# A change to a kernel

A Trainium2 kernel in raw Bass for eight cores. Each change is traced through the code before it is run; then its result is given, and at the end why.

## The inputs

From the reference program:

~~~python
kernel_name = 'mk_early_fusion_d2_tok_img768_r4_0912c6'
~~~

The reference program's inputs, by name, type and shape, before any split over the cores:

~~~text
x: float32 [32, 3, 64, 64]
txt: float32 [32, 77, 192]
L0_tok_W: float32 [192, 768]
L0_tok_b: float32 [192]
L0_attn_qkv_weight: float32 [576, 192]
L0_attn_qkv_bias: float32 [576]
L0_attn_proj_weight: float32 [192, 192]
L0_attn_proj_bias: float32 [192]
L0_ffn_gate_w: float32 [8, 192]
L0_ffn_shared_gate: float32 [2, 768, 192]
L0_ffn_shared_up: float32 [2, 768, 192]
L0_ffn_shared_down: float32 [2, 192, 768]
L0_ffn_routed_gate: float32 [8, 768, 192]
L0_ffn_routed_up: float32 [8, 768, 192]
L0_ffn_routed_down: float32 [8, 192, 768]
L1_attn_W_in: float32 [192, 1548]
L1_attn_conv_w: float32 [4, 1548]
L1_attn_theta_raw: float32 [1, 1, 12, 64, 1]
L1_attn_w_int_raw: float32 [1, 1, 6, 2, 64, 1]
L1_attn_decay_slopes: float32 [12]
L1_attn_score_scale: float32 [12]
L1_attn_score_bias: float32 [12]
L1_attn_phase_scale: float32 [12]
L1_attn_gated_norm_weight: float32 [1536]
L1_attn_W_readout: float32 [12, 128, 384]
L1_attn_W_gate: float32 [192, 1536]
L1_attn_W_out: float32 [2304, 192]
L1_ffn_ln1_g: float32 [192]
L1_ffn_ln1_b: float32 [192]
L1_ffn_qkv_w: float32 [576, 192]
L1_ffn_proj_w: float32 [192, 192]
L1_ffn_proj_b: float32 [192]
L1_ffn_ln2_g: float32 [192]
L1_ffn_ln2_b: float32 [192]
L1_ffn_gate_w: float32 [8, 192]
L1_ffn_gate_b: float32 [8]
L1_ffn_w1: float32 [8, 768, 192]
L1_ffn_b1: float32 [8, 768]
L1_ffn_w2: float32 [8, 192, 768]
L1_ffn_b2: float32 [8, 192]
~~~

## The kernel

This version passes the check below. Parts that the changes do not touch are left out, as marked.

~~~python
from contextlib import ExitStack, contextmanager
import numpy as np
import concourse.bass as bass
from concourse import mybir
F32 = mybir.dt.float32
BF16 = mybir.dt.bfloat16
I32 = mybir.dt.int32
ALU = mybir.AluOpType
ACT = mybir.ActivationFunctionType
X = mybir.AxisListType.X
NCORES = 8
BALL, NP_, NTXT, D = 32, 16, 77, 192
B = BALL // NCORES
L = NP_ + NTXT
T = B * L
TP = 124
TPG = 3
SPG = 4
GT = TP * TPG
G = T // GT
NTILE = T // TP
D1 = D - 128
KP = 768
HEADS, HD = 12, 16
HID, NE = 768, 8
IC = HID // 128
assert GT == SPG * L and G * GT == T and G == 1
class Core:
    def __init__(self, nc, ctx):
        self.nc = nc
        self.cleared = []
# ... lines 32 to 38 stand in the diff
        self.eps5 = self.sb(ctx, "eps5", [128, 1])
        self.eps6 = self.sb(ctx, "eps6", [128, 1])
        self.kbd = self.sb(ctx, "kbd", [128, HEADS // 4, SPG, 4, L])
        self.vo = self.sb(ctx, "vo", [L, SPG, HEADS, HD + 1])
        self.PS = ctx.enter_context(nc.psum_tensor("PS", [128, 8, 512], F32))
    def sb(self, ctx, name, shape, dt=F32):
        return ctx.enter_context(self.nc.sbuf_tensor(name, shape, dt))
# ... lines 46 to 58 left out
TTP = BALL * NTXT // NTT
# ... lines 60 to 62 left out
    at = first
# ... lines 64 to 67 left out
def embed(k, a, loads, mw):
    nc = k.nc
    KC = KP // 128
    with k.phase() as ctx:
# ... lines 72 to 82 left out
        consts = k.sem(ctx, "em_consts")
# ... lines 84 to 97 left out
        with nc.Block() as block:
# ... lines 99 to 118 left out
            def _(po):
                po.memset(k.kbd[:, :, :, :, :], 0.0)
                for u in range(SPG):
                    po.memset(k.vo[:, u, :, HD:HD + 1], 1.0)
            @block.vector
            def _(v):
# ... lines 125 to 130 stand in the diff
                    for x in tiles:
                        if x < NTT:
                            v.wait_ge(text_in[g], 16)
# ... lines 134 to 140 left out
                    v.reciprocal(rs[0:p, cols], sd[0:p, cols]).then_inc(rs_ready, 1)
# ... lines 142 to 144 left out
                    for x in tiles:
                        v.tensor_scalar(tok[0:p, x, :], tok[0:p, x, :], mv[0:p, x, 0:1], rs[0:p, x:x + 1],
                                        ALU.subtract, ALU.mult).then_inc(normed, 1)
                    v.wait_ge(normed, tiles[-1] + 1)
                    v.tensor_reduce(am[0:p, g, :], tok[0:p, cols, :].rearrange("p t d -> p d t"), X, ALU.max,
                                    apply_absolute_value=True).then_inc(am_ready, 1)
# ... lines 151 to 154 left out
            def _(pe):
                pe.wait_ge(patches_in, 64)
                pe.wait_ge(consts, 3)
                for m in range(NPT):
# ... lines 159 to 161 left out
                    pe.matmul(k.PS[:, m, 0:D], k.ones_row[:, :], bp[:, :], start=False, stop=True).then_inc(mm, 1)
                for q, (_, p) in enumerate(groups):
                    pe.wait_ge(am_ready, q + 1)
                    pe.transpose(k.PS[:, 4, q * TTP:q * TTP + p], am[0:p, q, 0:128], k.ident[0:p, 0:p])
                    ins = pe.transpose(k.PS[0:D1, 5, q * TTP:q * TTP + p], am[0:p, q, 128:D], k.ident[0:p, 0:p])
                ins.then_inc(turned, 1)
            @block.scalar
            def _(act):
                setup_scalar(act)
                def root(g):
                    tiles, p = groups[g]
                    cols = slice(tiles[0], tiles[-1] + 1)
                    act.wait_ge(aggr, tiles[-1] + 1)
                    act.activation(sd[0:p, cols], mv[0:p, cols, 1], ACT.Sqrt, bias=k.eps5[0:p, :]).then_inc(sd_ready, 1)
                act.preload_act_table(ACT.Sqrt)
                act.wait_ge(consts, 3)
                root(0)
                for m in range(NPT):
                    act.wait_ge(mm, m + 1)
                    act.activation(tok[:, NTT + m, :], k.PS[:, m, 0:D], ACT.Copy).then_inc(ev, 1)
# ... lines 182 to 184 left out
def layernorm(k, tag, src, keep=None, gain=None, loads=None, add=None):
    nc = k.nc
    with k.phase() as ctx:
# ... lines 188 to 201 left out
        with nc.Block() as block:
            @block.sync
            def _(sp):
                if gain:
                    for n, ap in enumerate(gain):
                        sp.dma_start(gb[0:128, n:n + 1], ap[0:128, :]).then_inc(gb_in, 16)
                        sp.dma_start(gb[0:D1, n + 2:n + 3], ap[128:D, :]).then_inc(gb_in, 16)
# ... lines 209 to 215 left out
            def _(v):
                for t in range(NTILE):
                    v.bn_stats(st[:, t * 6:(t + 1) * 6], src[:, t * D:(t + 1) * D]).then_inc(stats, 1)
# ... lines 219 to 224 left out
                for t in range(NTILE):
                    dst = xt[:, t, :] if keep is None else keep[:, t * D:(t + 1) * D]
                    v.tensor_scalar(dst, src[:, t * D:(t + 1) * D], mv[:, t * 2:t * 2 + 1],
                                    rs[:, t:t + 1], ALU.subtract, ALU.mult).then_inc(xt_ready, 1)
            @block.tensor
            def _(pe):
                if keep is not None:
                    return
                for j in range(NTILE):
                    pe.wait_ge(xt_ready, j + 1)
                    pe.transpose(k.PS[:, 0, j * TP:(j + 1) * TP], xt[:, j, 0:128], k.ident[0:TP, 0:TP])
                    ins = pe.transpose(k.PS[0:D1, 1, j * TP:(j + 1) * TP], xt[:, j, 128:D], k.ident[0:TP, 0:TP])
                ins.then_inc(turned, 1)
            @block.scalar
            def _(act):
                act.wait_ge(aggr, NTILE)
                act.activation(sd[:, :], mv[:, :].rearrange("p (t s) -> p t s", s=2)[:, :, 1], ACT.Sqrt,
                               bias=k.eps5[0:TP, :]).then_inc(sd_ready, 1)
                if keep is not None:
                    return
                if gain:
# ... lines 246 to 271 stand in the diff
            sp.dma_start(dst, src).then_inc(self.w_in, 16)
def attention(k, tag, resid, aw, smooth=False, sync_work=None, pool_work=None, vector_work=None):
    nc = k.nc
    NC = HEADS // 4
    NU = SPG * NC
    WQK = 2 * NC * 128
    WC = WQK + D
# ... lines 279 to 285 stand in the diff
        PT = k.sb(ctx, tag + "PT", [L, RING, 4, L])
        mx = k.sb(ctx, tag + "mx", [L, RING, 4])
# ... lines 288 to 299 stand in the diff
            if count > 0:
                e.wait_ge(s[sem], count)
        def ready(e):
            e.wait_ge(aw.w_in, 16 * len(aw.loads))
            if smooth:
                e.wait_ge(s["smoothed"], 4)
        def scores_of(n):
            return k.PS[0:L, SB[n % len(SB)], 0:4 * L].rearrange("p (j l) -> p j l", j=4)
        def values_of(u):
            return k.PS[0:L, OB[u // 2], (u % 2) * D:(u % 2 + 1) * D]
        def result_of(u):
            return k.PS[0:L, OB[u % 2], 0:HEADS * VA]
        with nc.Block() as block:
            @block.sync
            def _(sp):
                if sync_work:
# ... lines 316 to 329 stand in the diff
                    v.wait_ge(s["smooth_sum"], 2)
                    for c, n in enumerate((128, D1)):
                        v.scalar_tensor_tensor(sm[0:n, 8 + c:9 + c], sm[0:n, 4 + c:5 + c], 0.35, sm[0:n, 6 + c:7 + c],
                                               ALU.mult, ALU.add).then_inc(s["smooth_sum"], 1)
                    v.wait_ge(s["smooth_exp"], 2)
                    for c, n in enumerate((128, D1)):
                        v.tensor_scalar(sm[0:n, 10 + c:11 + c], sm[0:n, 10 + c:11 + c], 4.0 / 3.0, None, ALU.mult).then_inc(s["smooth_cs"], 1)
                    v.wait_ge(s["smooth_cs"], 2)
                    for c, n in enumerate((128, D1)):
                        v.tensor_scalar(sm[0:n, 12 + c:13 + c].bitcast(I32), sm[0:n, 10 + c:11 + c].bitcast(I32),
                                        -8388608, None, ALU.bitwise_and).then_inc(s["smooth_cs"], 1)
                    v.wait_ge(s["smooth_cs"], 4)
                    for c, n in enumerate((128, D1)):
# ... lines 343 to 360 stand in the diff
                    v.wait_ge(s["s_mm"], n + 1)
                    v.tensor_reduce(mx[:, h, :], scores_of(n), X, ALU.max).then_inc(s["mx_ready"], 1)
                    v.wait_ge(s["mx_ready"], n + 1)
                    after(v, "p_turned", n - RING + 1)
                    v.tensor_tensor(P[:, h, :, :], scores_of(n), mx[:, h, :].unsqueeze(2).to_broadcast([L, 4, L]),
                                    ALU.subtract).then_inc(s["s_free"], 1)
                def keep_v(u):
                    v.wait_ge(s["v_mm"], 2 * (u // 2 + 1))
                    v.tensor_copy(vo[:, u, :, 0:HD], values_of(u).rearrange("p (h d) -> p h d", d=HD)).then_inc(s["v_ev"], 1)
                def normalise(u):
                    h = u % 2
                    v.wait_ge(s["o_mm"], NC * (u + 1))
# ... lines 373 to 376 left out
                    v.tensor_tensor(o[:, h, :, :], oo[:, :, 0:HD], rz[:, h, :].unsqueeze(2).to_broadcast([L, HEADS, HD]),
                                    ALU.mult).then_inc(s["o_ready"], 1)
# ... lines 379 to 389 left out
                for j in range(TPG):
                    v.wait_ge(s["y_mm"], j + 1)
# ... lines 392 to 394 left out
            def _(act):
                if smooth:
                    act.wait_ge(s["smooth_max"], 2)
                    for c, n in enumerate((128, D1)):
                        for q, src in ((0, k.gmax), (2, sm[:, 2:4])):
                            act.activation(sm[0:n, 4 + q + c:5 + q + c], src[0:n, c:c + 1], ACT.Ln).then_inc(s["smooth_ln"], 1)
                    act.wait_ge(s["smooth_sum"], 4)
                    for c, n in enumerate((128, D1)):
                        act.activation(sm[0:n, 10 + c:11 + c], sm[0:n, 8 + c:9 + c], ACT.Exp).then_inc(s["smooth_exp"], 1)
                ready(act)
# ... lines 405 to 424 stand in the diff
                    p = P[:, n % RING, :, :]
                    act.activation(p, p, ACT.Exp, scale=float(HD) ** -0.5).then_inc(s["p_ready"], 1)
                def turned_p(n):
                    act.wait_ge(s["p_turned"], n + 1)
                    after(act, "o_mm", n - RING + 1)
                    act.activation(PT[:, n % RING, :, :], k.PS[0:L, TB[n % 2], 0:4 * L].rearrange("p (j l) -> p j l", j=4),
                                   ACT.Copy).then_inc(s["pt_ready"], 1)
# ... lines 432 to 438 stand in the diff
                for n in range(NU):
                    exps(n)
                    if n >= 1:
                        turned_p(n - 1)
                    if n >= 6 and n % NC == 0:
                        turned_out(n // NC - 2)
# ... lines 445 to 448 left out
            def _(pe):
                ready(pe)
                def q_or_k(half, c):
                    wc = slice((half * NC + c) * 128, (half * NC + c + 1) * 128)
                    y = k.PS[:, (SB, KB)[half][c], 0:GT]
                    pe.matmul(y, w0[:, wc], k.x0[:, :], start=True, stop=False)
                    pe.matmul(y, w1[:, wc], k.x1[:, :], start=False, stop=True).then_inc(s[("q_mm", "k_mm")[half]], 1)
# ... lines 456 to 465 stand in the diff
                        pe.wait_ge(s["q_ev"], min(n + 1, NC))
                        pe.wait_ge(s["k_ev_a"], c + 1)
                        pe.wait_ge(s["k_ev_v"], c + 1)
                    after(pe, "s_free", n - len(SB) + 1)
                    pe.matmul(k.PS[0:L, SB[n % len(SB)], 0:4 * L], qT[:, c, u * L:(u + 1) * L], kbd[:, c, u, :, :],
                              start=True, stop=True).then_inc(s["s_mm"], 1)
                def turn(n):
# ... lines 473 to 477 left out
                    for j in range(4):
                        ins = pe.transpose(k.PS[0:L, TB[n % 2], j * L:(j + 1) * L], P[:, n % RING, j, :], k.ident[0:L, 0:L])
                    ins.then_inc(s["p_turned"], 1)
                def weigh(n):
# ... lines 482 to 485 left out
                    for j in range(4):
                        hd = 4 * c + j
                        ins = pe.matmul(result_of(u)[:, hd * VA:(hd + 1) * VA], PT[:, n % RING, j, :], vo[:, u, hd, :],
                                        start=True, stop=True)
                    ins.then_inc(s["o_mm"], 1)
                def turn_o(u):
# ... lines 492 to 495 left out
                    pe.transpose(k.PS[0:D1, TO, L:2 * L], oc[:, 128:D], k.ident[0:L, 0:L]).then_inc(s["o_turned"], 1)
# ... lines 497 to 501 left out
                for n in range(NC):
                    scores(n)
                for n in range(NU):
                    if n + 3 < NU:
                        scores(n + 3)
                    turn(n)
                    if n >= 1:
# ... lines 509 to 527 stand in the diff
                project(2)
SLOTS = 3
class ExpertBuffers:
    def __init__(self, k, ctx, tag, up, down, n_up, gate, gate_b=None):
        self.up, self.down, self.n_up = up, down, n_up
        self.xh = k.sb(ctx, tag + "xh", [128, T], BF16)
        self.xl = k.sb(ctx, tag + "xl", [128, T], BF16)
        self.xr = k.sb(ctx, tag + "xr", [128, T], BF16)
        self.f0 = k.sb(ctx, tag + "f0", [128, SLOTS, n_up])
        self.f1 = k.sb(ctx, tag + "f1", [128, SLOTS, n_up])
        self.fd = k.sb(ctx, tag + "fd", [128, SLOTS, IC * D])
        self.ul, self.rl = (k.sb(ctx, tag + n, [128, SLOTS, n_up], BF16) for n in ("ul", "rl"))
        self.dl = k.sb(ctx, tag + "dl", [128, SLOTS, IC * D], BF16)
        self.w_in = [nc_sem(k, tag + f"w_in{h}") for h in range(SLOTS)]
        self.up_low = nc_sem(k, tag + "up_low")
        self.down_low = nc_sem(k, tag + "down_low")
        self.gate, self.gate_b = gate, gate_b
        self.g0 = k.sb(ctx, tag + "g0", [128, NE])
        self.g1 = k.sb(ctx, tag + "g1", [D1, NE])
        self.gbias = k.sb(ctx, tag + "gbias", [TP, NE])
        self.gate_in = nc_sem(k, tag + "gate_in")
        self.n_gate = 2 + (gate_b is not None)
    def load_gate(self, sp):
        sp.dma_start(self.g0[:, :], self.gate[0:128, :]).then_inc(self.gate_in, 16)
        sp.dma_start(self.g1[:, :], self.gate[128:D, :]).then_inc(self.gate_in, 16)
# ... lines 553 to 555 left out
    def load(self, sp, e):
        h = e % SLOTS
        for dst, src in ((self.f0[:, h, :], self.up[e, 0:128, :]),
# ... lines 559 to 562 left out
            sp.dma_start(dst, src).then_inc(self.w_in[h], 16)
    def high(self, full, h, cols):
        return full[:, h, cols].bitcast(BF16)[:, 1::2]
    def low_up(self, po, e):
# ... lines 567 to 570 left out
        po.tensor_tensor(self.rl[:, h, :], self.f1[:, h, :], self.high(self.f1, h, every), ALU.subtract).then_inc(self.up_low, 1)
# ... lines 572 to 574 left out
    def low_down(self, v, e):
        h = e % SLOTS
        v.wait_ge(self.w_in[h], 16 * self.N_LOADS * (e // SLOTS + 1))
        v.tensor_tensor(self.dl[:, h, :], self.fd[:, h, :], self.high(self.fd, h, slice(0, IC * D)), ALU.subtract).then_inc(self.down_low, 1)
def nc_sem(k, name):
    return k.nc.alloc_semaphore(name)
class Router:
    def __init__(self, k, ctx, tag, cw, on_softmax, eb, b2=None, n_cols=NE):
        self.k, self.cw, self.on_softmax, self.eb, self.b2 = k, cw, on_softmax, eb, b2
        self.cwv = cw[:, :].rearrange("p (t e) -> p t e", e=n_cols)
        self.n_cols = n_cols
        self.lg, self.pr, self.key, self.cand, self.oh1, self.oh2, self.rank = (
            k.sb(ctx, tag + n, [TP, NTILE, NE]) for n in ("lg", "pr", "key", "cand", "oh1", "oh2", "rank"))
        self.r1 = k.sb(ctx, tag + "r1", [TP, 8, NTILE])
        self.l_mm = k.sem(ctx, tag + "l_mm")
        self.l_ready = k.sem(ctx, tag + "l_ready")
        self.shifted = k.sem(ctx, tag + "shifted")
        self.exp_ready = k.sem(ctx, tag + "exp_ready")
        self.step = k.sem(ctx, tag + "step")
        self.x_high = k.sem(ctx, tag + "x_high")
        self.x_low = k.sem(ctx, tag + "x_low")
        self.done = 0
        if b2 is not None:
            self.b2s = k.sb(ctx, tag + "b2s", [NTILE * NE, NTILE, D])
            self.cwT = k.sb(ctx, tag + "cwT", [NTILE * NE, TP])
            self.b2_in = k.sem(ctx, tag + "b2_in")
            self.cw_ready = k.sem(ctx, tag + "cw_ready")
            self.cw_turned = k.sem(ctx, tag + "cw_turned")
            self.cwT_ready = k.sem(ctx, tag + "cwT_ready")
            self.b_mm = k.sem(ctx, tag + "b_mm")
            self.b_added = k.sem(ctx, tag + "b_added")
# ... lines 606 to 608 left out
    def load(self, sp):
        if self.b2 is not None:
            sp.dma_start(self.b2s[:, :, :], self.b2).then_inc(self.b2_in, 16)
    def logits(self, pe):
        k, eb = self.k, self.eb
        pe.wait_ge(eb.gate_in, 16 * eb.n_gate)
        for t in range(NTILE):
# ... lines 616 to 622 stand in the diff
        pe.transpose(self.k.PS[0:NTILE * NE, self.BANK, 0:TP], self.cw[:, :],
                     self.k.ident[0:TP, 0:TP]).then_inc(self.cw_turned, 1)
    def biases(self, pe, t):
        if t == 0:
            pe.wait_ge(self.b2_in, 16)
            pe.wait_ge(self.cwT_ready, 1)
        else:
            pe.wait_ge(self.b_added, t)
        pe.matmul(self.k.PS[0:TP, self.BANK, 0:D], self.cwT[:, :], self.b2s[:, t, :], start=True, stop=True).then_inc(self.b_mm, 1)
# ... lines 632 to 638 stand in the diff
                       ACT.Copy).then_inc(self.l_ready, 1)
        act.wait_ge(self.shifted, 1)
        act.activation(self.pr[:, :, :], self.pr[:, :, :], ACT.Exp).then_inc(self.exp_ready, 1)
    def turned_weights(self, act):
        act.wait_ge(self.cw_turned, 1)
        act.activation(self.cwT[:, :], self.k.PS[0:NTILE * NE, self.BANK, 0:TP], ACT.Copy).then_inc(self.cwT_ready, 1)
    def after(self, v, ins):
        self.done += 1
        ins.then_inc(self.step, 1)
        v.wait_ge(self.step, self.done)
    def shift(self, v):
        k, eb, lg = self.k, self.eb, self.lg
        for e in range(NE):
            ins = v.memset(self.rank[:, :, e], float(NE - e))
        self.after(v, ins)
        if self.n_cols > NE:
# ... lines 655 to 661 stand in the diff
            self.after(v, v.tensor_tensor(lg[:, :, :], lg[:, :, :], eb.gbias[:, :].unsqueeze(1).to_broadcast([TP, NTILE, NE]), ALU.add))
        self.after(v, v.tensor_reduce(self.r1[:, 0, :], lg[:, :, :], X, ALU.max))
        v.tensor_tensor(self.pr[:, :, :], lg[:, :, :], self.over(0), ALU.subtract).then_inc(self.shifted, 1)
# ... lines 665 to 670 left out
    def best(self, v, n):
        cand, oh = self.cand, (self.oh1, self.oh2)[n]
        src = self.pr if self.on_softmax else self.lg
        if n == 1:
            self.after(v, v.scalar_tensor_tensor(self.key[:, :, :], self.oh1[:, :, :], -1e30, src[:, :, :], ALU.mult, ALU.add))
            src = self.key
# ... lines 677 to 692 left out
    def add_biases(self, v, t):
        v.wait_ge(self.b_mm, t + 1)
        r = self.k.H[:, t * D:(t + 1) * D]
        v.tensor_tensor(r, self.k.PS[0:TP, self.BANK, 0:D], r, ALU.add).then_inc(self.b_added, 1)
def experts(k, tag, cw, n_exp, eb, gated, on_softmax, b1=None, b2=None, sync_more=None, pool_more=None):
# ... lines 698 to 700 left out
    NB = 3
    NCW = cw.shape[1] // NTILE
    assert IC % 2 == 0 and IC % NB == 0
    with k.phase() as ctx:
        xh, xl, xr, f0, f1, fd, ul, rl, dl = eb.xh, eb.xl, eb.xr, eb.f0, eb.f1, eb.fd, eb.ul, eb.rl, eb.dl
# ... lines 706 to 722 left out
        with nc.Block() as block:
# ... lines 724 to 740 left out
            def _(pe):
                def first(e, c):
                    n = e * IC + c
                    h = e % SLOTS
                    if n == 0:
                        pe.wait_ge(router.x_high, 2)
                        pe.wait_ge(router.x_low, 2)
                    if c == 0:
                        pe.wait_ge(eb.w_in[h], 16 * eb.N_LOADS * (e // SLOTS + 1))
                        pe.wait_ge(eb.up_low, e + 1)
                    after(pe, hf_ready, n - 1)
                    for q in range(NQ):
# ... lines 753 to 759 left out
                        ins = pe.matmul(y, rl[:, h, w], xr[:, :], start=False, stop=True)
                    ins.then_inc(up_mm, 1)
                def second(e, c):
# ... lines 763 to 765 left out
                    if c == 0:
                        pe.wait_ge(eb.down_low, e + 1)
                    w = slice(c * D, (c + 1) * D)
                    dh = eb.high(fd, h, w)
                    for j in range(TPG):
# ... lines 771 to 776 left out
                        ins = pe.matmul(y, lo[:, c % NB, t], dh, start=False, stop=(c == IC - 1))
                    ins.then_inc(down_mm, 1)
# ... lines 779 to 792 left out
            def _(act):
# ... lines 794 to 797 left out
                for e in range(n_exp):
                    for c in range(IC):
# ... lines 800 to 805 left out
                        else:
                            after(act, lo_ready, n - 1)
                            act.activation(hf[:, c % 2, :], k.PS[:, bank, 0:GT], ACT.Gelu,
                                           bias=b1s[:, e * IC + c:e * IC + c + 1]).then_inc(hf_ready, 1)
# ... lines 810 to 813 left out
                        act.activation(hi[:, c % NB, :], hf[:, c % 2, :], ACT.Copy).then_inc(hi_ready, 1)
            @block.vector
            def _(v):
                def add(e):
# ... lines 818 to 820 left out
                    for j in range(TPG):
                        r = k.H[:, j * D:(j + 1) * D]
                        v.scalar_tensor_tensor(r, k.PS[0:TP, 4 + j, 0:D], cw[:, j * NCW + e:j * NCW + e + 1], r,
                                               ALU.mult, ALU.add).then_inc(y_added, 1)
                router.shift(v)
                for e in range(n_exp):
                    for c in range(IC):
                        n = e * IC + c
                        if gated:
                            v.wait_ge(act_ready, n + 1)
                            after(v, lo_ready, n - 1)
                            v.tensor_tensor(hf[:, c % 2, :], sg[:, c % 2, :], k.PS[:, 2 * (c % 2) + 1, 0:GT],
                                            ALU.mult).then_inc(hf_ready, 1)
# ... lines 834 to 842 left out
                        if b2 is not None and e == 1 and c >= IC - NTILE:
                            v.wait_ge(y_added, TPG)
# ... lines 845 to 847 left out
                        v.tensor_tensor(lo[:, c % NB, :], hf[:, c % 2, :], hi[:, c % NB, :], ALU.subtract).then_inc(lo_ready, 1)
# ... lines 849 to 851 left out
KH, KQ, HH = 12, 6, 64
NKC = KH // 2
NQC = KQ // 2
NZ = 1 + NKC + 2 * NQC
KS = 4
# ... lines 857 to 860 left out
assert len(KV_AT) == NKC == 6 and len(Q_AT) == NQC and NZ == 13
def heads_of(c):
    return 4 * (c // 2) + c % 2, 4 * (c // 2) + 2 + c % 2
PART = 32
class MixerWeights:
# ... lines 866 to 874 stand in the diff
        self.par = sb("par", [128, 4, NKC])
        self.nw = sb("nw", [128, KH])
        self.hp = sb("hp", [KH, 8])
        self.tw = sb("tw", [KH, GT])
        self.mask = sb("mask", [128, GT])
        self.mean = sb("mean", [128, 128])
        self.halfpi = sb("halfpi", [128, 1])
        self.sel = sb("sel", [3 * PART, NKC * 128])
        self.sel3 = k.sb(ctx, tag + "sel3", [3 * PART, NKC, 128], BF16)
        self.small_loads = [(self.par[:, 0:3, :], a["mm_par"]), (self.hp[:, 0:3], a["mm_hp"]), (self.tw[:, :], a["c_dist"])]
# ... lines 885 to 893 stand in the diff
        self.readout_in = nc_sem(k, tag + "readout_in")
    def load_small(self, sp):
        for dst, src in self.small_loads:
            sp.dma_start(dst, src).then_inc(self.small_in, 16)
    def load_part(self, sp, part):
        for dst, src in (self.readout_loads, self.out_loads, self.in_loads, self.gate_loads)[part]:
            sp.dma_start(dst, src).then_inc(self.readout_in if part == 0 else self.w_in, 16)
# ... lines 901 to 911 left out
def mixer_setup(k, ctx, mw):
    par, hp, tw = mw.par, mw.hp, mw.tw
    s = {n: k.sem(ctx, "mm_" + n) for n in ("par_a", "par_v", "tw_a", "par_ready", "tw_ready")}
    def scalar(act):
# ... lines 916 to 922 left out
        act.activation(hp[:, 5:6], hp[:, 4:5], ACT.Ln, bias=1.0).then_inc(s["par_a"], 1)
# ... lines 924 to 926 left out
    def vector(v):
        v.memset(mw.halfpi[:, :], float(np.pi / 2))
        v.wait_ge(s["par_a"], 3)
        v.tensor_scalar(par[:, 0, :], par[:, 0, :], -2.999, -0.001, ALU.mult, ALU.add).then_inc(s["par_v"], 1)
        v.tensor_scalar(par[:, 3, :], par[:, 1, :], 1e-6, None, ALU.add).then_inc(s["par_v"], 1)
        v.scalar_tensor_tensor(hp[:, 6:7], hp[:, 2:3], 0.0, hp[:, 5:6], ALU.max, ALU.add).then_inc(s["par_v"], 1)
        v.wait_ge(s["par_v"], 3)
        v.reciprocal(par[:, 3, :], par[:, 3, :]).then_inc(s["par_v"], 1)
        v.tensor_scalar(hp[:, 7:8], hp[:, 6:7], -1.0, None, ALU.mult).then_inc(s["tw_ready"], 1)
        v.wait_ge(s["par_v"], 4)
        v.scalar_tensor_tensor(par[:, 1, :], par[:, 1, :], float(HH) ** -0.5, par[:, 3, :], ALU.mult, ALU.mult).then_inc(s["par_v"], 1)
        v.wait_ge(s["par_v"], 5)
        v.tensor_tensor(par[:, 3, :], par[:, 0, :], par[:, 2, :], ALU.mult).then_inc(s["par_ready"], 1)
    return scalar, vector
def memory_mixer(k, tag, mw):
    nc = k.nc
    NWO = 3 * NKC
    with k.phase() as ctx:
        wi0, wi1, wg0, wg1, wr, wo, cwt = mw.wi0, mw.wi1, mw.wg0, mw.wg1, mw.wr, mw.wo, mw.cwt
# ... lines 946 to 953 left out
        one = lambda n: k.sb(ctx, tag + n, [128, GT])
        two = lambda n: k.sb(ctx, tag + n, [128, 2, GT])
# ... lines 956 to 972 left out
        def loaded(e):
            e.wait_ge(mw.w_in, 16 * len(mw.loads))
        with nc.Block() as block:
            @block.tensor
            def _(pe):
                loaded(pe)
                def conv(m):
# ... lines 980 to 983 left out
                    pe.matmul(y, wi1[:, wc], k.x1[:, :], start=False, stop=True).then_inc(s["z_mm"], 1)
# ... lines 985 to 994 left out
                def gate(c, i):
# ... lines 996 to 1001 left out
                    pe.matmul(y, wg1[:, wc], k.x1[:, :], start=False, stop=True).then_inc(s["g_mm"], 1)
# ... lines 1003 to 1016 left out
                def out_product(c, q):
                    pe.wait_ge(s["y_ready"], 4 * c + (1, 3, 4)[q])
                    n = 3 * c + q
                    for j in range(TPG):
                        t = slice(j * TP, (j + 1) * TP)
                        y = y0[:, c % 2, q, t] if q < 2 else y1[:, c % 2, t]
                        ins = pe.matmul(out_tile(j), y, wo[:, n, :], start=(n == 0 and j != 1), stop=(n == NWO - 1 and j != 0))
# ... lines 1024 to 1159 left out
            def _(v):
                loaded(v)
                def taps(m):
# ... lines 1163 to 1166 left out
                    for q in range(1, KS):
                        ins = v.scalar_tensor_tensor(zs[:, :, q:L], ps[:, :, 0:L - q], cwt[0:n, m, KS - 1 - q:KS - q], zs[:, :, q:L],
# ... lines 1169 to 1202 left out
                def phase(c):
# ... lines 1204 to 1211 left out
                    v.scalar_tensor_tensor(cs[:, c % 2, 1, :], z[:, KV_AT[c], :], par[:, 3, c:c + 1], a, ALU.mult, ALU.mult).then_inc(s["phi_ready"], 1)
                def running(c):
                    p = c % 2
                    v.wait_ge(s["rot_ready"], c + 1)
                    for h in range(2):
                        v.tensor_tensor_scan(ri[:, p, h, :], mask[:, :], ri[:, p, h, :], 0.0, ALU.mult, ALU.add).then_inc(s["run_v"], 1)
                    v.wait_ge(s["cc_ready"], c + 1)
                    v.wait_ge(s["run_v"], c * 2 + 2)
                    v.tensor_tensor(ri[:, p, :, :], ri[:, p, :, :], cc[:, p, :].unsqueeze(1).to_broadcast([128, 2, GT]), ALU.mult).then_inc(s["run_ready"], 1)
                def match(c):
                    p = c % 2
                    v.wait_ge(s["prod_ready"], c + 1)
                    for i, hd in enumerate(heads_of(c)):
                        w = slice(64 * i, 64 * i + 64)
                        v.tensor_tensor(f[0:64, hd, :], ma[w, p, 0, :], mb[w, p, 1, :], ALU.add)
                        v.tensor_tensor(f[64:128, hd, :], ma[w, p, 1, :], mb[w, p, 0, :], ALU.subtract).then_inc(s["f_ready"], 1)
                def gated(c):
                    v.wait_ge(s["g_ready"], 2 * c + 2)
                    for i, hd in enumerate(heads_of(c)):
                        v.wait_ge(s["f_ready"], 2 * c + i + 1)
                        ins = v.tensor_tensor(f[:, hd, :], f[:, hd, :], sg[:, c % 3, i, :], ALU.mult)
                    ins.then_inc(s["h_ready"], 1)
                def values(n):
# ... lines 1235 to 1237 left out
                    v.scalar_tensor_tensor(y0[:, c % 2, i, :], t0[:, i, :], 1.0, k.PS[:, RO[(3 * n) % len(RO)], 0:GT], ALU.add, ALU.mult).then_inc(s["y_ready"], 1)
                def rest(n):
# ... lines 1240 to 1243 left out
                    v.scalar_tensor_tensor(y1[vr, c % 2, :], t1[vr, :], 1.0, k.PS[vr, RO[(3 * n + 2) % len(RO)], 0:GT], ALU.add, ALU.mult).then_inc(s["y_ready"], 1)
# ... lines 1245 to 1274 left out
            def _(po):
                loaded(po)
                po.memset(parts[:, :, :], 0.0).then_inc(s["parts_set"], 1)
                def split_weights():
# ... lines 1279 to 1284 left out
                    po.tensor_tensor(rest, pw[:, :], high, ALU.subtract).then_inc(s["parts_v"], 1)
# ... lines 1286 to 1288 left out
                    po.tensor_tensor(low, rest, mid, ALU.subtract).then_inc(s["parts_ready"], 1)
                    po.wait_ge(s["parts_ready"], 1)
                def rotate(c):
# ... lines 1292 to 1295 left out
                    po.tensor_tensor(ri[:, p, :, :], cs[:, p, :, :], kvw[:, p, :].unsqueeze(1).to_broadcast([128, 2, GT]), ALU.mult).then_inc(s["rot_ready"], 1)
                def products(c):
# ... lines 1298 to 1302 left out
                    for m, q in ((ma, 0), (mb, 1)):
                        qq = z[:, Q_AT[c // 2][q], :].unsqueeze(1).to_broadcast([128, 2, GT])
                        ins = po.tensor_tensor(m[:, p, :, :], ri[:, p, :, :], qq, ALU.mult)
                    ins.then_inc(s["prod_ready"], 1)
# ... lines 1307 to 1313 left out
                for n in range(KH):
                    hd = heads_of(n // 2)[n % 2]
                    po.tensor_tensor(f[:, hd, :], f[:, hd, :], rs[:, :], ALU.mult).then_inc(s["hn_ready"], 1)
def program(nc, a, out):
    with ExitStack() as ctx:
        k = Core(nc, ctx)
        mw = MixerWeights(k, ctx, "mm_", a)
# ... lines 1321 to 1327 stand in the diff
                for e in range(SLOTS):
                    eb.load(sp, e)
            def first_low(po):
                for e in range(SLOTS):
                    eb.low_up(po, e)
            embed(k, a, first_loads, mw)
            layernorm(k, "ln1_", k.H)
            attention(k, "at1_", k.H, aw, smooth=True, pool_work=first_low, vector_work=eb.first_low_down)
            layernorm(k, "ln2_", k.H)
            experts(k, "ex1_", cw, NE + 2, eb, True, True, sync_more=mw.load_part, pool_more=mw.scale)
        layernorm(k, "ln3_", k.H)
# ... lines 1339 to 1345 stand in the diff
                eb.load_gate(sp)
                for e in range(SLOTS):
                    eb.load(sp, e)
            def second_low(po):
                for e in range(SLOTS):
                    eb.low_up(po, e)
# ... lines 1352 to 1366 left out
def layout(x):
    def col(v, n=1):
        return v.reshape(-1, n)
    def heads32(w):
        p = np.zeros((HEADS, 32) + w.shape[1:], w.dtype)
        p[:, 0:HD] = w.reshape((HEADS, HD) + w.shape[1:])
# ... lines 1373 to 1390 stand in the diff
    down = np.concatenate([x["L0_ffn_routed_down"], x["L0_ffn_shared_down"]])
    a["ex1_up"] = np.concatenate([gate, up], axis=1).transpose(0, 2, 1)
    a["ex1_down"] = down.transpose(0, 2, 1)
    pair = np.array([[heads_of(c)[i] * HH + f for i in range(2) for f in range(HH)] for c in range(NKC)])
    nk = KH * HH
    qcol = nk + KH + 2 * np.arange(KQ * HH).reshape(NQC, 128)
    def chunks(w):
        z = np.zeros(w.shape[:-1] + (NZ, 128), w.dtype)
        z[..., 0, 0:KH] = w[..., nk:nk + KH]
        z[..., KV_AT, :] = w[..., pair]
# ... lines 1401 to 1414 stand in the diff
    order = np.stack([odd if h % 4 >= 2 else even for h in range(KH)])
    a["mm_wr"] = np.take_along_axis(x["L1_attn_W_readout"], order[:, None, :], axis=2).transpose(1, 0, 2)
    w = x["L1_attn_W_out"].reshape(KH, EX, D)
    by_chunk = w[[list(heads_of(c)) for c in range(NKC)]]
    rest = by_chunk[:, :, 128:].reshape(NKC, 1, 128, D)
    a["mm_wo"] = np.concatenate([by_chunk[:, :, :128], rest], axis=1).reshape(3 * NKC, 128, D).transpose(1, 0, 2)
    a["c_sel"] = np.zeros((3 * PART, NKC, 128), np.float32)
    for c in range(NKC):
        for i, h in enumerate(heads_of(c)):
            a["c_sel"][h::PART, c, HH * i:HH * i + HH] = 1
    pos = np.tile(np.arange(L), SPG)
    a["c_dist"] = np.tile((MAXLEN - 1 - pos).astype(np.float32), (KH, 1))
    a["c_mask"] = np.tile((pos > 0).astype(np.float32), (128, 1))
# ... lines 1428 to 1436 stand in the diff
    a["ex2_down"] = x["L1_ffn_w2"].transpose(0, 2, 1)
    half = NTILE
    a["ex2_b2"] = np.zeros((half, NE, half, D), np.float32)
    for t in range(half):
        a["ex2_b2"][t, :, t] = x["L1_ffn_b2"]
    a["ex2_b2"] = a["ex2_b2"].reshape(half * NE, half, D)
# ... lines 1443 to 1452 left out
    for core in range(NCORES):
# ... lines 1454 to 1462 left out
~~~

## The check

Each version is built for the chip and then run in the instruction-level simulator with its race detector on. The run must end, and the outputs must be finite and agree with the reference within bounds. A version can fail by a data race, a semaphore race, a deadlock, NaN or inf, wrong values, a read of memory that it has not written, or a refusal by the build. The simulator fills memory that was never written with NaN and refuses most reads of bytes that still belong to an earlier tile.

## Change 1, to the kernel above

~~~diff
--- before.py
+++ after.py
@@ -32,7 +32,7 @@
         self.stored = nc.alloc_semaphore("stored")
         self.H = self.sb(ctx, "H", [TP, NTILE * D])
         self.x0 = self.sb(ctx, "x0", [128, T])
-        self.x1 = self.sb(ctx, "x1", [D1, T])
+        self.x1 = self.sb(ctx, "x1", [128, T])
         self.gmax = self.sb(ctx, "gmax", [128, 2])
         self.ident = self.sb(ctx, "ident", [128, 128])
         self.ones_row = self.sb(ctx, "ones_row", [1, 128])
@@ -125,6 +125,9 @@
                 v.memset(k.ones_row[:, :], 1.0).then_inc(consts, 1)
                 v.memset(k.eps5[:, :], 1e-5).then_inc(consts, 1)
                 v.memset(k.eps6[:, :], 1e-6).then_inc(consts, 1)
+                v.memset(k.x1[D1:128, :], 0.0).then_inc(consts, 1)
+                v.wait_ge(consts, 4)
+                v.memset(k.x1[D1:D1 + 1, :], 1.0)
                 setup_vector(v)
                 for g, (tiles, p) in enumerate(groups):
                     cols = slice(tiles[0], tiles[-1] + 1)
@@ -246,26 +249,21 @@
                     act.wait_ge(gb_in, 64)
                 act.wait_ge(turned, 1)
                 for c, (dst, n) in enumerate(((k.x0, 128), (k.x1, D1))):
+                    dst = dst[0:n, :]
                     if gain:
-                        act.activation(dst[:, :], k.PS[0:n, c, 0:GT], ACT.Identity,
+                        act.activation(dst, k.PS[0:n, c, 0:GT], ACT.Identity,
                                        scale=gb[0:n, 2 * c:2 * c + 1], bias=gb[0:n, 2 * c + 1:2 * c + 2])
                     else:
-                        act.activation(dst[:, :], k.PS[0:n, c, 0:GT], ACT.Copy)
+                        act.activation(dst, k.PS[0:n, c, 0:GT], ACT.Copy)
 class AttentionWeights:
-    def __init__(self, k, ctx, tag, w, proj, proj_b, qk_b=None, v_b=None):
+    def __init__(self, k, ctx, tag, w, proj):
         cols = w.shape[1]
         self.w0 = k.sb(ctx, tag + "w0", [128, cols])
-        self.w1 = k.sb(ctx, tag + "w1", [D1, cols])
+        self.w1 = k.sb(ctx, tag + "w1", [128, cols])
         self.p0 = k.sb(ctx, tag + "p0", [128, D])
-        self.p1 = k.sb(ctx, tag + "p1", [D1, D])
-        self.pb = k.sb(ctx, tag + "pb", [1, D])
-        self.loads = [(self.w0[:, :], w[0:128, :]), (self.w1[:, :], w[128:D, :]), (self.p0[:, :], proj[0:128, :]),
-                      (self.p1[:, :], proj[128:D, :]), (self.pb[:, :], proj_b)]
-        self.qkb = self.vb = None
-        if qk_b is not None:
-            self.qkb = k.sb(ctx, tag + "qkb", [128, qk_b.shape[1]])
-            self.vb = k.sb(ctx, tag + "vb", [1, D])
-            self.loads += [(self.qkb[:, :], qk_b), (self.vb[:, :], v_b)]
+        self.p1 = k.sb(ctx, tag + "p1", [128, D])
+        self.loads = [(self.w0[:, :], w[0:128, :]), (self.w1[:, :], w[128:256, :]), (self.p0[:, :], proj[0:128, :]),
+                      (self.p1[:, :], proj[128:256, :])]
         self.w_in = nc_sem(k, tag + "w_in")
     def load(self, sp):
         for dst, src in self.loads:
@@ -279,7 +277,7 @@
     VA = HD + 1
     RING = 4
     with k.phase() as ctx:
-        w0, w1, p0, p1, pb, qkb, vb = aw.w0, aw.w1, aw.p0, aw.p1, aw.pb, aw.qkb, aw.vb
+        w0, w1, p0, p1 = aw.w0, aw.w1, aw.p0, aw.p1
         kbd, vo = k.kbd, k.vo
         qT = k.sb(ctx, tag + "qT", [128, NC, GT])
         P = k.sb(ctx, tag + "P", [L, RING, 4, L])
@@ -288,12 +286,12 @@
         rz = k.sb(ctx, tag + "rz", [L, 2, HEADS])
         o = k.sb(ctx, tag + "o", [L, 2, HEADS, HD])
         oT0 = k.sb(ctx, tag + "oT0", [128, GT])
-        oT1 = k.sb(ctx, tag + "oT1", [D1, GT])
+        oT1 = k.sb(ctx, tag + "oT1", [128, GT])
         sm = k.sb(ctx, tag + "sm", [128, 16])
         names = ("smooth_max", "smooth_ln", "smooth_sum", "smooth_exp", "smooth_cs", "smooth_inv", "smoothed",
                  "q_mm", "k_mm", "q_ev", "k_ev_a", "k_ev_v", "v_mm", "v_ev", "s_mm", "mx_ready",
                  "s_free", "p_ready", "p_turned", "pt_ready", "o_mm", "rz_ready", "o_ready", "o_turned", "ot_ready",
-                 "y_mm")
+                 "y_mm", "rows_set", "ones_set")
         s = {n: k.sem(ctx, tag + n) for n in names}
         SB, KB, TB, TO, OB = (0, 1, 2), (3, 4, 5), (4, 5), 3, (6, 7)
         def after(e, sem, count):
@@ -316,14 +314,18 @@
                     sync_work(sp)
             @block.gpsimd
             def _(po):
+                po.memset(oT1[D1:128, :], 0.0).then_inc(s["rows_set"], 1)
+                po.wait_ge(s["rows_set"], 1)
+                po.memset(oT1[D1:D1 + 1, :], 1.0).then_inc(s["ones_set"], 1)
+                po.wait_ge(s["ones_set"], 1)
                 if pool_work:
                     pool_work(po)
             @block.vector
             def _(v):
                 if smooth:
                     v.wait_ge(aw.w_in, 16 * len(aw.loads))
-                    for c, (xx, ww, n) in enumerate(((k.x0, w0, 128), (k.x1, w1, D1))):
-                        v.tensor_reduce(sm[0:n, 2 + c:3 + c], ww[:, :], X, ALU.max, apply_absolute_value=True).then_inc(s["smooth_max"], 1)
+                    for c, (ww, n) in enumerate(((w0, 128), (w1, D1))):
+                        v.tensor_reduce(sm[0:n, 2 + c:3 + c], ww[0:n, :], X, ALU.max, apply_absolute_value=True).then_inc(s["smooth_max"], 1)
                     v.wait_ge(s["smooth_ln"], 4)
                     for c, n in enumerate((128, D1)):
                         v.tensor_scalar(sm[0:n, 6 + c:7 + c], sm[0:n, 6 + c:7 + c], -0.65, None, ALU.mult).then_inc(s["smooth_sum"], 1)
@@ -343,18 +345,15 @@
                         v.reciprocal(sm[0:n, 14 + c:15 + c], sm[0:n, 12 + c:13 + c]).then_inc(s["smooth_inv"], 1)
                     v.wait_ge(s["smooth_inv"], 2)
                     for c, (xx, ww, n) in enumerate(((k.x0, w0, 128), (k.x1, w1, D1))):
-                        v.tensor_scalar(ww[:, :], ww[:, :], sm[0:n, 12 + c:13 + c], None, ALU.mult).then_inc(s["smoothed"], 1)
-                        v.tensor_scalar(xx[:, :], xx[:, :], sm[0:n, 14 + c:15 + c], None, ALU.mult).then_inc(s["smoothed"], 1)
+                        v.tensor_scalar(ww[0:n, :], ww[0:n, :], sm[0:n, 12 + c:13 + c], None, ALU.mult).then_inc(s["smoothed"], 1)
+                        v.tensor_scalar(xx[0:n, :], xx[0:n, :], sm[0:n, 14 + c:15 + c], None, ALU.mult).then_inc(s["smoothed"], 1)
                 ready(v)
                 def keep_k(c):
                     v.wait_ge(s["k_mm"], c + 1)
                     for j in (2, 3):
                         r = slice(32 * j, 32 * j + 32)
                         src = k.PS[r, KB[c], 0:GT].rearrange("p (s l) -> p s l", s=SPG)
-                        if qkb is not None:
-                            ins = v.tensor_scalar(kbd[r, c, :, j, :], src, qkb[r, NC + c:NC + c + 1], None, ALU.add)
-                        else:
-                            ins = v.tensor_copy(kbd[r, c, :, j, :], src)
+                        ins = v.tensor_copy(kbd[r, c, :, j, :], src)
                     ins.then_inc(s["k_ev_v"], 1)
                 def shift(n):
                     h = n % RING
@@ -405,20 +404,13 @@
                 act.preload_act_table(ACT.Exp)
                 def keep_q(c):
                     act.wait_ge(s["q_mm"], c + 1)
-                    if qkb is not None:
-                        ins = act.activation(qT[:, c, :], k.PS[:, SB[c], 0:GT], ACT.Identity, bias=qkb[:, c:c + 1])
-                    else:
-                        ins = act.activation(qT[:, c, :], k.PS[:, SB[c], 0:GT], ACT.Copy)
-                    ins.then_inc(s["q_ev"], 1)
+                    act.activation(qT[:, c, :], k.PS[:, SB[c], 0:GT], ACT.Copy).then_inc(s["q_ev"], 1)
                 def keep_k(c):
                     act.wait_ge(s["k_mm"], c + 1)
                     for j in (0, 1):
                         r = slice(32 * j, 32 * j + 32)
                         src = k.PS[r, KB[c], 0:GT].rearrange("p (s l) -> p s l", s=SPG)
-                        if qkb is not None:
-                            ins = act.activation(kbd[r, c, :, j, :], src, ACT.Identity, bias=qkb[r, NC + c:NC + c + 1])
-                        else:
-                            ins = act.activation(kbd[r, c, :, j, :], src, ACT.Copy)
+                        ins = act.activation(kbd[r, c, :, j, :], src, ACT.Copy)
                     ins.then_inc(s["k_ev_a"], 1)
                 def exps(n):
                     act.wait_ge(s["s_free"], n + 1)
@@ -432,7 +424,7 @@
                 def turned_out(u):
                     act.wait_ge(s["o_turned"], u + 1)
                     act.activation(oT0[:, u * L:(u + 1) * L], k.PS[:, TO, 0:L], ACT.Copy)
-                    act.activation(oT1[:, u * L:(u + 1) * L], k.PS[0:D1, TO, L:2 * L], ACT.Copy).then_inc(s["ot_ready"], 1)
+                    act.activation(oT1[0:D1, u * L:(u + 1) * L], k.PS[0:D1, TO, L:2 * L], ACT.Copy).then_inc(s["ot_ready"], 1)
                 for c in range(NC):
                     keep_q(c)
                     keep_k(c)
@@ -456,10 +448,7 @@
                 def values(u):
                     t = slice(u * L, (u + 1) * L)
                     pe.matmul(values_of(u), k.x0[:, t], w0[:, WQK:WC], start=True, stop=False)
-                    ins = pe.matmul(values_of(u), k.x1[:, t], w1[:, WQK:WC], start=False, stop=vb is None)
-                    if vb is not None:
-                        ins = pe.matmul(values_of(u), k.ones_row[:, 0:L], vb[:, :], start=False, stop=True)
-                    ins.then_inc(s["v_mm"], 1)
+                    pe.matmul(values_of(u), k.x1[:, t], w1[:, WQK:WC], start=False, stop=True).then_inc(s["v_mm"], 1)
                 def scores(n):
                     u, c = divmod(n, NC)
                     if u == 0:
@@ -509,19 +498,16 @@
                         weigh(n - 1)
                     if n >= 6 and n % NC == 0:
                         turn_o(n // NC - 2)
-                def bias(j):
-                    pe.matmul(k.PS[0:TP, SB[j], 0:D], k.ones_row[:, 0:TP], pb[:, :], start=True, stop=False)
                 def project(j):
                     pe.wait_ge(s["ot_ready"], ((j + 1) * TP - 1) // L + 1)
                     t = slice(j * TP, (j + 1) * TP)
                     y = k.PS[0:TP, SB[j], 0:D]
-                    pe.matmul(y, oT0[:, t], p0[:, :], start=False, stop=False)
+                    pe.matmul(y, oT0[:, t], p0[:, :], start=True, stop=False)
                     pe.matmul(y, oT1[:, t], p1[:, :], start=False, stop=True).then_inc(s["y_mm"], 1)
                 weigh(NU - 1)
                 pe.wait_ge(s["s_free"], NU)
-                for j in range(TPG):
-                    bias(j)
                 turn_o(SPG - 2)
+                pe.wait_ge(s["ones_set"], 1)
                 project(0)
                 turn_o(SPG - 1)
                 project(1)
@@ -616,7 +602,7 @@
             y = k.PS[0:TP, self.BANK, t * NE:(t + 1) * NE]
             c = slice(t * TP, (t + 1) * TP)
             pe.matmul(y, k.x0[:, c], eb.g0[:, :], start=True, stop=False)
-            ins = pe.matmul(y, k.x1[:, c], eb.g1[:, :], start=False, stop=True)
+            ins = pe.matmul(y, k.x1[0:D1, c], eb.g1[:, :], start=False, stop=True)
         ins.then_inc(self.l_mm, 1)
     def turn_weights(self, pe):
         pe.wait_ge(self.cw_ready, 1)
@@ -632,7 +618,7 @@
     def scalar(self, act):
         k, eb = self.k, self.eb
         act.activation(eb.xh[:, :], k.x0[:, :], ACT.Copy).then_inc(self.x_high, 1)
-        act.activation(eb.xr[0:D1, :], k.x1[:, :], ACT.Copy).then_inc(self.x_high, 1)
+        act.activation(eb.xr[0:D1, :], k.x1[0:D1, :], ACT.Copy).then_inc(self.x_high, 1)
         act.preload_act_table(ACT.Exp)
         act.wait_ge(self.l_mm, 1)
         act.activation(self.lg[:, :, :], k.PS[0:TP, self.BANK, 0:NTILE * NE].rearrange("p (t e) -> p t e", e=NE),
@@ -655,7 +641,7 @@
             self.after(v, v.memset(self.cwv[:, :, NE:self.n_cols], 0.5))
         v.wait_ge(self.x_high, 2)
         v.tensor_tensor(eb.xl[:, :], k.x0[:, :], eb.xh[:, :], ALU.subtract).then_inc(self.x_low, 1)
-        v.tensor_tensor(eb.xr[D1:2 * D1, :], k.x1[:, :], eb.xr[0:D1, :], ALU.subtract).then_inc(self.x_low, 1)
+        v.tensor_tensor(eb.xr[D1:2 * D1, :], k.x1[0:D1, :], eb.xr[0:D1, :], ALU.subtract).then_inc(self.x_low, 1)
         v.wait_ge(self.l_ready, 1)
         if eb.gate_b is not None:
             v.wait_ge(eb.gate_in, 16 * eb.n_gate)
@@ -866,9 +852,9 @@
     def __init__(self, k, ctx, tag, a):
         sb = lambda n, shape: k.sb(ctx, tag + n, shape)
         self.wi0 = sb("wi0", [128, NZ * 128])
-        self.wi1 = sb("wi1", [D1, NZ * 128])
+        self.wi1 = sb("wi1", [128, NZ * 128])
         self.wg0 = sb("wg0", [128, KH * 128])
-        self.wg1 = sb("wg1", [D1, KH * 128])
+        self.wg1 = sb("wg1", [128, KH * 128])
         self.wr = sb("wr", [128, KH, 2 * EX])
         self.wo = sb("wo", [128, 3 * NKC, D])
         self.cwt = sb("cwt", [128, NZ, KS])
@@ -885,9 +871,9 @@
         self.readout_loads = [(self.sel[:, :], a["c_sel"].rearrange("p c n -> p (c n)")), (self.nw[:, :], a["mm_nw"]),
                               (self.wr[:, :, :], a["mm_wr"])]
         self.out_loads = [(self.wo[:, :, :], a["mm_wo"])]
-        self.in_loads = [(self.wi0[:, :], a["mm_wi"][0:128, :]), (self.wi1[:, :], a["mm_wi"][128:D, :])]
+        self.in_loads = [(self.wi0[:, :], a["mm_wi"][0:128, :]), (self.wi1[:, :], a["mm_wi"][128:256, :])]
         self.gate_loads = [(self.cwt[:, :, :], a["mm_cw"]), (self.mask[:, :], a["c_mask"]), (self.mean[:, :], a["c_mean"]),
-                           (self.wg0[:, :], a["mm_wg"][0:128, :]), (self.wg1[:, :], a["mm_wg"][128:D, :])]
+                           (self.wg0[:, :], a["mm_wg"][0:128, :]), (self.wg1[:, :], a["mm_wg"][128:256, :])]
         self.loads = self.out_loads + self.in_loads + self.gate_loads
         self.w_in = nc_sem(k, tag + "w_in")
         self.small_in = nc_sem(k, tag + "small_in")
@@ -1321,7 +1307,7 @@
         with ExitStack() as part:
             eb = ExpertBuffers(k, part, "ex1_", a["ex1_up"], a["ex1_down"], 2 * HID, a["rt1_gate"])
             cw = k.sb(part, "cw1", [TP, NTILE * (NE + 2)])
-            aw = AttentionWeights(k, part, "at1_", a["at1_w"], a["at1_proj"], a["at1_proj_b"], a["at1_qk_b"], a["at1_v_b"])
+            aw = AttentionWeights(k, part, "at1_", a["at1_w"], a["at1_proj"])
             def first_loads(sp):
                 aw.load(sp)
                 eb.load_gate(sp)
@@ -1339,7 +1325,7 @@
         memory_mixer(k, "mm_", mw)
         with ExitStack() as part:
             k.Zr = k.sb(part, "Zr", [TP, NTILE * D])
-            aw = AttentionWeights(k, part, "at2_", a["at2_w"], a["at2_proj"], a["at2_proj_b"])
+            aw = AttentionWeights(k, part, "at2_", a["at2_w"], a["at2_proj"])
             eb = ExpertBuffers(k, part, "ex2_", a["ex2_up"], a["ex2_down"], HID, a["rt2_gate"], a["rt2_gate_b"])
             cw = k.sb(part, "cw2", [TP, NTILE * NE])
             def second_loads(sp):
@@ -1373,18 +1359,21 @@
         return p.reshape((HEADS * 32,) + w.shape[1:])
     def qkv(w):
         return np.concatenate([heads32(w[0:D]), heads32(w[D:2 * D]), w[2 * D:3 * D]], axis=0).T
+    def full(w, last=None):
+        rows = np.zeros((256,) + w.shape[1:], w.dtype)
+        rows[0:D] = w
+        if last is not None:
+            rows[D] = last
+        return rows
     a = {}
     a["patches"] = x["x"].reshape(BALL, 3, 4, 16, 4, 16).transpose(3, 5, 1, 0, 2, 4).reshape(KP, BALL * NP_)
     a["tokWT"] = x["L0_tok_W"].T
     a["tok_b"] = x["L0_tok_b"].reshape(1, D)
     a["txt"] = x["txt"]
     a["c_ident"] = np.eye(128, dtype=np.float32)
-    a["at1_w"] = qkv(x["L0_attn_qkv_weight"])
     b = x["L0_attn_qkv_bias"]
-    a["at1_qk_b"] = np.concatenate([heads32(b[0:D]), heads32(b[D:2 * D])]).reshape(6, 128).T
-    a["at1_v_b"] = b[2 * D:].reshape(1, D)
-    a["at1_proj"] = x["L0_attn_proj_weight"].T
-    a["at1_proj_b"] = x["L0_attn_proj_bias"].reshape(1, D)
+    a["at1_w"] = full(qkv(x["L0_attn_qkv_weight"]), np.concatenate([heads32(b[0:D]), heads32(b[D:2 * D]), b[2 * D:]]))
+    a["at1_proj"] = full(x["L0_attn_proj_weight"].T, x["L0_attn_proj_bias"])
     a["rt1_gate"] = x["L0_ffn_gate_w"].T
     gate = np.concatenate([x["L0_ffn_routed_gate"], x["L0_ffn_shared_gate"]])
     up = np.concatenate([x["L0_ffn_routed_up"], x["L0_ffn_shared_up"]])
@@ -1401,14 +1390,14 @@
         z[..., [q[0] for q in Q_AT], :] = w[..., qcol]
         z[..., [q[1] for q in Q_AT], :] = w[..., qcol + 1]
         return z
-    a["mm_wi"] = chunks(x["L1_attn_W_in"]).reshape(D, NZ * 128)
+    a["mm_wi"] = full(chunks(x["L1_attn_W_in"]).reshape(D, NZ * 128))
     a["mm_cw"] = chunks(x["L1_attn_conv_w"]).transpose(2, 1, 0)
     ph = np.repeat(x["L1_attn_phase_scale"], HH)
     a["mm_par"] = np.stack([x["L1_attn_theta_raw"].reshape(-1)[pair], x["L1_attn_w_int_raw"].reshape(-1)[pair],
                             ph[pair]]).transpose(2, 0, 1)
     a["mm_hp"] = np.stack([x["L1_attn_score_scale"], x["L1_attn_score_bias"], x["L1_attn_decay_slopes"]], axis=1)
     a["mm_nw"] = x["L1_attn_gated_norm_weight"].reshape(KH, 128).T
-    a["mm_wg"] = x["L1_attn_W_gate"]
+    a["mm_wg"] = full(x["L1_attn_W_gate"])
     val, gt = np.arange(EX), EX + np.arange(EX)
     even = np.concatenate([val[:128], gt[:128], val[128:], gt[128:]])
     odd = np.concatenate([val[:128], gt[:128], gt[128:], val[128:]])
@@ -1428,9 +1417,8 @@
     a["c_mean"] = np.full((128, 128), 1.0 / (KH * 2 * HH), np.float32)
     a["ln1_g"], a["ln1_b"] = col(x["L1_ffn_ln1_g"]), col(x["L1_ffn_ln1_b"])
     a["ln2_g"], a["ln2_b"] = col(x["L1_ffn_ln2_g"]), col(x["L1_ffn_ln2_b"])
-    a["at2_w"] = qkv(x["L1_ffn_qkv_w"])
-    a["at2_proj"] = x["L1_ffn_proj_w"].T
-    a["at2_proj_b"] = x["L1_ffn_proj_b"].reshape(1, D)
+    a["at2_w"] = full(qkv(x["L1_ffn_qkv_w"]))
+    a["at2_proj"] = full(x["L1_ffn_proj_w"].T, x["L1_ffn_proj_b"])
     a["rt2_gate"], a["rt2_gate_b"] = x["L1_ffn_gate_w"].T, x["L1_ffn_gate_b"].reshape(1, NE)
     a["ex2_up"] = x["L1_ffn_w1"].transpose(0, 2, 1)
     a["ex2_b1"] = x["L1_ffn_b1"].reshape(NE * IC, 128).T
~~~

### Trace

1. The diff, in order.
- Core: `x1` becomes [128, T].
- embed, vector: three lines after eps6. They zero `x1[D1:128]` with a fourth `consts` increment, wait for 4, and write ones to row D1.
- layernorm, scalar: `dst[0:n, :]`.
- AttentionWeights: `w1`, `p1` get 128 rows; `pb`, `qkb`, `vb` and their loads go.
- attention: `oT1` gets 128 rows; semaphores `rows_set`, `ones_set`; two GpSimd memsets; smoothing sliced to `[0:n]`; bias branches removed from `keep_k`, `keep_q`, `values`; `bias(j)` removed and `project` starts the group; PE waits `ones_set`.
- Router: three reads become `x1[0:D1]`.
- MixerWeights: `wi1`, `wg1` get 128 rows, loaded from DRAM rows 128:256.
- program and layout: calls lose the bias arguments; `full` pads to 256 rows, with the bias in row D.

2. Embed constants. The printed increments are ones_row 1, eps5 2, eps6 3, then the zero memset 4. `pe.wait_ge(consts, 3)` and `act.wait_ge(consts, 3)` stay. Can the fourth increment satisfy a wait for 3 before eps6 is written? All four come from VectorE, which the Trainium skill's PSUM page calls a strict FIFO queue, so the third counted is eps6. Neither waiter needs x1. The vector's own wait for 4 needs only its own earlier instructions, so it cannot block for ever.

3. `v.memset(k.x1[D1:D1 + 1, :], 1.0)` overlaps the zero memset in partition 64. Could the zeros land last? `v.wait_ge(consts, 4)` stands between them and is met only by completion of the zero memset. Starts are at partition 64 with 64 and 1 partitions, fp32 SBUF, legal for VectorE. The ones memset carries no increment. Its first reader is `values`/`q_or_k` in attention, two Blocks later. Layernorm's `act.activation(dst, ...)` into x0 also carries no increment and is read by PE in the next Block; the same Block boundary orders both. Further vector instructions (`setup_vector`, the token work with its semaphores) follow the memset in embed as well.

4. Does anyone destroy row 64 of x1? layernorm writes x0 with n=128 and `dst[0:64, :]` of x1. Smoothing writes `xx[0:n, :]`, n=64 for x1. The Router only reads `x1[0:D1]`. So row 64 stays 1.0 and rows 65..127 stay 0.0 through both attentions and the mixer in every printed line.

5. Weights. `qkv` gives 384+384+192 rows transposed to [192, 960]; WC = 2\*3\*128+192 = 960. The bias row is heads32 (12\*32 = 384), 384, and 192 values: 960. `full` puts it at row 192, which `w[128:256, :]` carries to w1 row 64, facing the ones row. The 128-row load fills every partition that the matmul reads. `aw.loads` now has 4 entries and both waits use `16 * len(aw.loads)` = 64. The semaphore is counted by that same list, so no wait is left short.

6. Smoothing. Would the bias be rescaled or enter the maximum? The reduction is `ww[0:n, :]` with n=64 for w1, so row 64 is outside. The multiplications are over `ww[0:n, :]` and `xx[0:n, :]`; bias × 1 remains unscaled. `smooth_max` still reaches 2 and `smoothed` 4. The scalar operands `sm[0:n, ...]` match the new 64-partition views. The old per-partition Q and K biases appear in the matmul sum; padded head rows have zero bias, so they add nothing.

7. Q/K/V. `keep_q`, `keep_k` on both engines keep their increments on the last instruction. In `values`, the x1 matmul now has stop=True and carries `v_mm`; `keep_v` waits 2\*(u//2+1), so two per bank, as the counts require. For at2, `full(qkv(...))` without `last` leaves row 64 zero and adds 1 × 0.

8. `oT1`. GpSimd zeroes rows 64..127 (`rows_set` 1), waits, writes ones to row 64 (`ones_set` 1), waits, then runs `pool_work`. Q7 completion is covered by those waits, as the GPSIMD page demands between Pool instructions that touch the same bytes. ScalarE writes `oT1[0:D1, ...]`. Is that write racing with the memset? The partitions 0..63 and 64..127 are disjoint. PE waits `ones_set` 1 before `project(0)`; that implies the zero memset too, since GpSimd waited for it first. Nothing before the memsets waits on another engine, so no cycle forms.

9. `project`. j=0 waits ot_ready 123//93+1 = 2, after `turn_o(2)` issued; j=1 waits 247//93+1 = 3 after `turn_o(3)`; j=2 waits 371//93+1 = 4. Each writes bank SB[j] = 0, 1, 2 with start=True on oT0, then accumulates oT1. Does removing `bias` lose the guard against the vector reading scores there? `pe.wait_ge(s["s_free"], NU)` remains above, at 12. The start clears the bank's bits in all four quadrants (124 partitions), which the PSUM page asks of a group's first matmul, and no other group is open in that bank. `turn_o` goes to bank 3. `y_mm` still rises once per j. The bias enters from p1 row 64 = proj row 192 times oT1 row 64 = 1.

10. Router and mixer. `g1` has 64 partitions and pairs with `x1[0:D1, c]`. In the xr line both inputs start at partition 0, so the VectorE quadrant hazard is absent. `wi1` and `wg1` have 128 rows, fully loaded from the 256-row DRAM arrays, rows 64..127 zero; against x1's finite rows they contribute 0, including under the ones row. `mw.loads` keeps its length. The matmul contraction is 128 on both operands.

11. Space. Tensors with fewer partitions already reserve their bytes on all 128, so the wider shapes cost nothing, and pb, qkb, vb free some. Two added semaphores per attention are small; the full semaphore total is not printed.

12. Weighing. No step ends in a fault. The riskiest new access is the full-height read of `oT1[:, t]` by PE; `pe.wait_ge(s["ones_set"], 1)` behind the GpSimd wait for `rows_set` closes it. Next is row 64 of x1, kept intact by the `[0:n]` slices. The forecast is that it passes, with the remaining doubt in unprinted users of x1.

Verdict before the run: it passes the check (chance of passing: 92 in 100).

### Result

The version passed the check. It also gave the right result on a Trainium2 chip.

## Why change 1 passed

A near version failed with a data race:

~~~text
RaceCondition: Serialization hazard (Pool instruction with Q7 core 0 writing SBUF partitions 64-79 then Pool instruction with Q7 core 4 writing SBUF partitions 64-79): the earlier instruction is Pool instruction #11 and engine Pool is only synchronized with Pool instructions through #10 when the current instruction issues; two Q7 cores both reading, or both writing, the same 16 SBUF partitions at the same time can corrupt data and hang the Pool engine (seen on trn2 hardware). Make the Pool engine wait for the earlier instruction's completion before it issues the current one.
Earlier instruction:
[cut]
~~~

From that version to this one:

~~~diff
--- before.py
+++ after.py
@@ -318,4 +318,5 @@
                 po.wait_ge(s["rows_set"], 1)
                 po.memset(oT1[D1:D1 + 1, :], 1.0).then_inc(s["ones_set"], 1)
+                po.wait_ge(s["ones_set"], 1)
                 if pool_work:
                     pool_work(po)
~~~

The easiest place to break is the join between attention's new one-row GpSimd memset and the `pool_work(po)` that follows. `po.memset(oT1[D1:D1 + 1, :], 1.0)` starts at partition 64. Pool cores are counted from the operand's start, so core 0 writes there. In the first attention `pool_work` is `first_low`, which calls `low_up`; its printed `po.tensor_tensor(self.rl[:, h, :], ...)` starts at partition 0 and spans 128, so core 4 writes 64-79. The tensors differ, but the 16 partitions are the same.

The line that keeps this right is `po.wait_ge(s["ones_set"], 1)` directly before `if pool_work:`. The near version lacks exactly that line, and its message reports core 0 then core 4 writing partitions 64-79, with Pool synchronized only through #10 when #11 was the earlier instruction. Only the ones memset raises `ones_set`, so the one added line shows that #11 is that memset. The message as printed does not name the later instruction; it is one that `pool_work` issues, and `low_up` is partly left out.

The deciding rule comes from the message: two Q7 cores both writing the same 16 partitions at one time can corrupt data and hang Pool, so Pool must wait for the earlier completion. PE's own `ones_set` wait orders only the matmul read. This version passed in the simulator and on the chip; no chip run of the near version is shown.

The trace in hindsight. Step 8 decided it, since it saw both Pool waits, but its reason for them is false. It says "as the GPSIMD page demands between Pool instructions that touch the same bytes". That page speaks of reading partitions that a different core wrote. The two memsets both start at partition 64, so core 0 writes partition 64 in each, and the page's rule does not reach that pair either. The printed `low_up` instruction does not touch `oT1`; what the second `ones_set` wait prevents is core 0 and core 4 writing partitions 64-79 together, in different tensors. Step 8 never compared start partitions 64 and 0. Step 12 in turn credits `ones_set` only for PE's read. The recounted numbers hold: 960 columns, 64 for the loads, `ot_ready` 2, 3 and 4, `s_free` 12. The result settles step 12's doubt about unprinted users of `x1` and step 11's unprinted semaphore total.

To carry over. When a change adds a GpSimd instruction whose operand starts at a partition other than 0, compare the cores and 16-partition groups it uses with those of the next Pool instruction, even on a different tensor, and look for a completion wait on Pool itself between them.
